# A change to a kernel

A Trainium2 kernel in raw Bass for eight cores. Each change is traced through the code before it is run; then its result is given, and at the end why.

## The inputs

From the reference program:

~~~python
kernel_name = 'mk_rec_standalone_d1_rec_r8_054f4d'
~~~

The reference program's inputs, by name, type and shape, before any split over the cores:

~~~text
r_sequence_ids: int32 [1024, 200]
r_retrieved_indices: int32 [1024, 50]
L0_rec_item_embeddings: float32 [12500, 512]
L0_rec_W_rec: float32 [512, 512]
L0_rec_b_rec: float32 [512]
L0_rec_gate_W: float32 [512, 1024]
L0_rec_gate_b: float32 [512]
L0_rec_proj_W: float32 [12500, 512]
L0_rec_proj_b: float32 [12500]
~~~

## The kernel

This version passes the check below.

~~~python
from contextlib import ExitStack
import concourse.bass as bass
from concourse import mybir
ACT = mybir.ActivationFunctionType
ALU = mybir.AluOpType
F32 = mybir.dt.float32
F32R = mybir.dt.float32r
BF16 = mybir.dt.bfloat16
I32 = mybir.dt.int32
U16 = mybir.dt.uint16
U8 = mybir.dt.uint8
FP8 = mybir.dt.float8e5
P = 128
CORES = 8
BATCH, SEQ, TOPK, ITEMS, HID = 1024, 200, 50, 12500, 512
ROWS = BATCH // CORES
KT = HID // P
HI = -(-(ITEMS + 1) // P)
TILE_HIST, TILE_RETR = SEQ // 2, TOPK // 2
TILE_IDS = TILE_HIST + TILE_RETR
LO_WORDS, HI_WORDS = P // 2, HI // 2
RETR_WEIGHT = 256
FP8_ONE, FP8_RETR_WEIGHT = 0x3C, 0x5C
NO_ITEM = 63 << 8
SIDE, DUP = 4, 4
GROUP_ROWS = 4 * [24] + [16, 8, 4, 4]
GROUP_FIRST = [sum(GROUP_ROWS[:g]) for g in range(len(GROUP_ROWS))]
GROUPS, G = len(GROUP_ROWS), max(GROUP_ROWS)
ONEHOTS = 4
ACT_GROUPS = 4
TABLE_ROWS = 8
TABLE_SPANS = [(g, r, min(r + TABLE_ROWS, GROUP_FIRST[g] + GROUP_ROWS[g]))
               for g in range(GROUPS) for r in range(GROUP_FIRST[g], GROUP_FIRST[g] + GROUP_ROWS[g], TABLE_ROWS)]
TABLES = len(TABLE_SPANS)
TABLE_SLOTS = 3
WARM_UP, BETWEEN, KEEP_BUSY = 31, {0: 4, 1: 4, 2: 4}, 5
NCOL = 512
NBLK = -(-ITEMS // NCOL)
LAST_COLS = ITEMS - (NBLK - 1) * NCOL
BIAS_P, BIAS_N = 125, 100
QUARTERS = 4
QUARTER = P // QUARTERS
BIAS_COLS = NBLK // QUARTERS * NCOL + LAST_COLS
E_UNITS = HI // 2
W_UNITS = NBLK * KT // 2
UNITS = E_UNITS + W_UNITS
RAW, EXTRA, PARTS = 16, 8, 4
TAIL = 2
COUNT_AT = 2
BIAS_STORE, BIAS_LOAD = 20, 36
GATE_AFTER = RAW - 1
EARLY_SPLITS, SPLIT_AT = 1, 1
STAGE = 3
STORES = [sum(i % STAGE == s for i in list(range(NBLK // 2)) + [NBLK // 2 - 1, NBLK // 2]) for s in range(STAGE)]
assert NBLK % QUARTERS == 1 and ROWS == P and TILE_IDS <= P and HI % 2 == 0 and BIAS_P * BIAS_N == ITEMS and TAIL < PARTS
assert SEQ < RETR_WEIGHT and TOPK < RETR_WEIGHT
assert 4 * EXTRA * 2 * HID <= 2 * G * ONEHOTS * 2 * (LO_WORDS + HI_WORDS)
EARLY = (2 * 2 * G * ONEHOTS * (LO_WORDS + HI_WORDS) + 2 * (LO_WORDS + SIDE * HI_WORDS + P + DUP * 2 * ROWS)
         + (2 * 4 + 5 * 2) * 2 * ROWS + 2 * HI * ROWS)
SPARE = EARLY - 4 * (EXTRA * 2 * HID + STAGE * 2 * NCOL + 2 * HID + 5 * KT * ROWS) - 2 * BIAS_COLS
def group_tables(g):
    return [i for i in range(TABLES) if TABLE_SPANS[i][0] == g]
def block_cols(n):
    return NCOL if n < NBLK - 1 else LAST_COLS
def raw_slot(u):
    if u < E_UNITS:
        return u % RAW
    w = (u - E_UNITS) % (RAW + EXTRA)
    return RAW + w if w < EXTRA else (E_UNITS + w - EXTRA) % RAW
def raw_before(u):
    return next((v for v in range(u - 1, -1, -1) if raw_slot(v) == raw_slot(u)), None)
def raw_loads(u):
    return sum(raw_slot(v) == raw_slot(u) for v in range(u + 1))
def load_order():
    order, w = [], E_UNITS
    for u in range(E_UNITS):
        order.append(u)
        if u == GATE_AFTER:
            order.append("gate")
        if u >= RAW + 4 and u % 4 == 0 and w < E_UNITS + EXTRA:
            order.append(w)
            w += 1
    return order + list(range(w, UNITS))
def build(nc, ids, emb, w_rec, b_rec, w_gate, b_gate, w_proj, b_proj, out):
    bias_dram = nc.dram_tensor("bias_dram", (3, ITEMS), BF16, kind="Internal").ap()
    with ExitStack() as ctx:
        def sb(name, shape, dt, stack=ctx):
            return stack.enter_context(nc.sbuf_tensor(name, shape, dt))
        def sem(name):
            return ctx.enter_context(nc.semaphore(name))
        raw = sb("raw", [P, RAW, 2 * HID], F32)
        high = sb("high", [P, PARTS, 2 * HID], F32R)
        low = sb("low", [P, PARTS, 2 * HID], F32R)
        weight = sb("weight", [P, PARTS, 2, 2, ROWS], F32R)
        ident = sb("ident", [P, P], F32)
        ones = sb("ones", [P, P], BF16)
        brec_sb = sb("brec_sb", [P, KT], F32)
        bgate_sb = sb("bgate_sb", [P, KT], F32)
        bias_sb = sb("bias_sb", [P, BIAS_N], F32)
        bias_part = sb("bias_part", [P, 3, BIAS_N], BF16)
        row_i = sb("row_i", [P, 1], I32)
        is_hist = sb("is_hist", [P, 1], F32)
        is_retr = sb("is_retr", [P, 1], F32)
        wrap = sb("wrap", [P, 1], F32)
        bad_hist = sb("bad_hist", [P, 1], F32)
        word_factor = sb("word_factor", [P, 1], F32)
        word_shift = sb("word_shift", [P, 1], F32)
        length = sb("length", [P, 1], F32)
        recip = sb("recip", [P, 1], F32)
        sigmoid_out = sb("sigmoid_out", [P, 1], F32)
        with ExitStack() as early:
            lo_word = sb("lo_word", [P, ONEHOTS, 2 * G, LO_WORDS], U16, early)
            hi_word = sb("hi_word", [P, ONEHOTS, 2 * G // SIDE, HI_WORDS, SIDE], U16, early)
            lo_ramp = sb("lo_ramp", [P, LO_WORDS], U16, early)
            hi_ramp = sb("hi_ramp", [P, HI_WORDS, SIDE], U16, early)
            column = sb("column", [P, P], U16, early)
            lo_runs = sb("lo_runs", [P, 2 * ROWS, DUP], U16, early)
            raw_ids = sb("raw_ids", [P, 2 * ROWS], I32, early)
            from_end = sb("from_end", [P, 2 * ROWS], F32, early)
            no_item = sb("no_item", [P, 2 * ROWS], BF16, early)
            mask = sb("mask", [P, 2, ROWS], BF16, early)
            item = sb("item", [P, 2 * ROWS], U16, early)
            lo_id = sb("lo_id", [P, 2 * ROWS], U16, early)
            hi_id = sb("hi_id", [P, 2 * ROWS], U16, early)
            counts = sb("counts", [P, HI, ROWS], U16, early)
        with ExitStack() as later:
            raw_extra = sb("raw_extra", [P, EXTRA, 2 * HID], F32, later)
            bias_row = sb("bias_row", [P, BIAS_COLS], BF16, later)
            stage = sb("stage", [P, STAGE, 2 * NCOL], F32, later)
            pooled = sb("pooled", [P, HID], F32, later)
            retr = sb("retr", [P, HID], F32, later)
            pooled_t = sb("pooled_t", [P, KT, ROWS], F32, later)
            retr_t = sb("retr_t", [P, KT, ROWS], F32, later)
            user = sb("user", [P, KT, ROWS], F32, later)
            gate = sb("gate", [P, KT, ROWS], F32, later)
            mix = sb("mix", [P, KT, ROWS], F32, later)
            sb("spare", [P, SPARE // 4], F32, later)
            wgate_sb = sb("wgate_sb", [P, 2 * KT, HID], F32, later)
            wrec_sb = sb("wrec_sb", [P, KT, HID], F32, later)
        mix_high, mix_low = (weight[:, slot, :, :, :].rearrange("p t w b -> p (t w) b") for slot in (0, 1))
        psum = ctx.enter_context(nc.psum_tensor("psum", [P, 8, 512], F32))
        hist_sum, retr_sum = psum[:, 0, :], psum[:, 1, :]
        table = psum[:, 2:8, :].rearrange("p (s c) (d n) -> p s (c d) n", s=TABLE_SLOTS, d=TABLE_ROWS // 2)
        valid_count = psum[:, 2, 0:1]
        pooled_turn = psum[:, 2:4, 0:2 * P].rearrange("p h (k b) -> p h k b", k=2)
        retr_turn = psum[:, 4, :].rearrange("p (k b) -> p k b", k=KT)
        user_sum = [psum[:, bank, 0:ROWS] for bank in (5, 6, 7, 0)]
        gate_sum = [psum[:, bank, 0:ROWS] for bank in (1, 2, 3, 4)]
        logits = [psum[:, bank, 0:NCOL] for bank in (5, 6, 7, 0, 1, 2, 3, 4)]
        def raw_of(u):
            s = raw_slot(u)
            return raw[:, s, :] if s < RAW else raw_extra[:, s - RAW, :]
        def width(u):
            return 2 * HID if u < E_UNITS else 2 * block_cols((u - E_UNITS) // 2)
        def cols_of(g):
            return slice(2 * GROUP_FIRST[g], 2 * (GROUP_FIRST[g] + GROUP_ROWS[g]))
        def sets_of(g):
            return 2 * GROUP_ROWS[g] // SIDE
        lo_bytes = lo_word.rearrange("p s c w -> p (s c w)").bitcast(FP8)\
            .rearrange("p (s c v) -> p s c v", s=ONEHOTS, v=P)
        hi_bytes = hi_word.rearrange("p s h j r -> p (s h j r)").bitcast(FP8)\
            .rearrange("p (s h j r c) -> p s h j r c", s=ONEHOTS, h=2 * G // SIDE, r=SIDE, c=2)
        count_bytes = counts.bitcast(U8).rearrange("p h (b c) -> p h c b", c=2)
        ids_loaded = sem("ids_loaded")
        small_loaded = sem("small_loaded")
        raw_loaded = [sem(f"raw_loaded{s}") for s in range(RAW + EXTRA)]
        weights_loaded = sem("weights_loaded")
        bias_stored = sem("bias_stored")
        bias_loaded = sem("bias_loaded")
        stored = [sem(f"stored{s}") for s in range(STAGE)]
        ramps_ready = sem("ramps_ready")
        dve_step = sem("dve_step")
        mask_ready = sem("mask_ready")
        lo_split = sem("lo_split")
        lo_spread = sem("lo_spread")
        hi_compared = sem("hi_compared")
        lo_compared = sem("lo_compared")
        late_hi_ready = sem("late_hi_ready")
        hi_ready = sem("hi_ready")
        lo_ready = sem("lo_ready")
        table_ready = sem("table_ready")
        table_taken = sem("table_taken")
        count_ready = sem("count_ready")
        length_ready = sem("length_ready")
        bias_ready = sem("bias_ready")
        high_ready = sem("high_ready")
        low_ready = sem("low_ready")
        hist_weight_ready = sem("hist_weight_ready")
        retr_weight_ready = sem("retr_weight_ready")
        early_weight_ready = sem("early_weight_ready")
        unit_used = sem("unit_used")
        hist_done = sem("hist_done")
        pooled_ready = sem("pooled_ready")
        pooled_turned = sem("pooled_turned")
        pooled_t_ready = sem("pooled_t_ready")
        retr_ready = sem("retr_ready")
        retr_turned = sem("retr_turned")
        retr_t_ready = sem("retr_t_ready")
        user_done = sem("user_done")
        user_ready = sem("user_ready")
        gate_done = sem("gate_done")
        gate_ready = sem("gate_ready")
        mix_ready = sem("mix_ready")
        block_taken = sem("block_taken")
        block = ctx.enter_context(nc.Block())
        @block.sync
        def _(sp):
            def load_unit(u):
                before = raw_before(u)
                if before is not None:
                    sp.wait_ge(low_ready, before + 1)
                elif raw_slot(u) >= RAW:
                    sp.wait_ge(unit_used, 1)
                src = emb[u] if u < E_UNITS else w_proj[u - E_UNITS]
                sp.dma_start(raw_of(u)[:, 0:width(u)], src[:, 0:width(u)]).then_inc(raw_loaded[raw_slot(u)], 16)
            sp.dma_start(raw_ids[:, :], ids).then_inc(ids_loaded, 16)
            for step in load_order():
                if step == "gate":
                    sp.dma_start(wgate_sb[:, :, :], w_gate).then_inc(weights_loaded, 16)
                    sp.dma_start(wrec_sb[:, :, :], w_rec).then_inc(weights_loaded, 16)
                else:
                    load_unit(step)
                    if step == RAW - 1:
                        sp.dma_start(brec_sb[:, :], b_rec).then_inc(small_loaded, 16)
                        sp.dma_start(bgate_sb[:, :], b_gate).then_inc(small_loaded, 16)
                        sp.dma_start(bias_sb[0:BIAS_P, :], b_proj).then_inc(small_loaded, 16)
        @block.gpsimd
        def _(pool):
            nc.gpsimd.iota(row_i[:, :], pattern=[[0, 1]], base=0, channel_multiplier=1).then_inc(ramps_ready, 1)
            nc.gpsimd.memset(ones[:, :], 1.0).then_inc(ramps_ready, 1)
            nc.gpsimd.iota(hi_ramp[:, :, :], pattern=[[2 * P, HI_WORDS], [0, SIDE]], base=P,
                           channel_multiplier=0).then_inc(ramps_ready, 1)
            nc.gpsimd.iota(lo_ramp[:, :], pattern=[[2, LO_WORDS]], base=1, channel_multiplier=0)\
                .then_inc(ramps_ready, 1)
            nc.gpsimd.iota(column[:, :], pattern=[[1, P]], base=0, channel_multiplier=0).then_inc(ramps_ready, 1)
        @block.scalar
        def _(act):
            def spread_lo(cols):
                nc.scalar.activation(lo_runs[:, cols, :],
                                     lo_id[:, cols].unsqueeze(2).broadcast_to([P, cols.stop - cols.start, DUP]),
                                     ACT.Copy).then_inc(lo_spread, 1)
            def take_table(i):
                _, first, stop = TABLE_SPANS[i]
                act.wait_ge(table_ready, i + 1)
                nc.scalar.activation(
                    counts[:, :, first:stop],
                    table[:, i % TABLE_SLOTS, 0:stop - first, 0:HI].rearrange("p b h -> p h b"),
                    ACT.Copy).then_inc(table_taken, 1)
            def hi_onehots(g):
                act.wait_ge(hi_compared, g + 1)
                words = hi_word[:, g % ONEHOTS, 0:sets_of(g)]
                nc.scalar.activation(words, words, ACT.Relu, scale=word_factor[:, :], bias=word_shift[:, :])\
                    .then_inc(hi_ready, 1)
            def retr_weight(u):
                nc.scalar.activation(weight[:, u % PARTS, :, 1, :], count_bytes[:, 2 * u:2 * u + 2, 1, :],
                                     ACT.Copy).then_inc(retr_weight_ready, 1)
            def split_high(u):
                act.wait_ge(raw_loaded[raw_slot(u)], 16 * raw_loads(u))
                if u >= PARTS:
                    act.wait_ge(unit_used, u - PARTS + 1)
                nc.scalar.activation(high[:, u % PARTS, 0:width(u)], raw_of(u)[:, 0:width(u)],
                                     ACT.Copy).then_inc(high_ready, 1)
            def store_bias():
                act.wait_ge(bias_ready, 1)
                act.dma_start(bias_dram.rearrange("j (p n) -> p j n", p=BIAS_P),
                              bias_part[0:BIAS_P, :, :]).then_inc(bias_stored, 16)
            def load_bias():
                act.wait_ge(bias_stored, 16)
                whole = bias_dram[:, 0:(NBLK - 1) * NCOL].rearrange("j (n c) -> j n c", c=NCOL)
                for r in range(QUARTERS):
                    act.dma_start(bias_row[QUARTER * r:QUARTER * r + 3, 0:NBLK // QUARTERS * NCOL],
                                  whole[:, r::QUARTERS, :]).then_inc(bias_loaded, 16)
                act.dma_start(bias_row[0:3, NBLK // QUARTERS * NCOL:], bias_dram[:, (NBLK - 1) * NCOL:])\
                    .then_inc(bias_loaded, 16)
            def take_logits(n):
                s, half = n // 2 % STAGE, n % 2
                act.wait_ge(unit_used, E_UNITS + (n + 1) * KT // 2)
                if n // 2 >= STAGE and half == 0:
                    act.wait_ge(stored[s], 16 * (n // 2 // STAGE))
                nc.scalar.activation(stage[:, s, half * NCOL:half * NCOL + block_cols(n)], logits[n % 8][:, 0:block_cols(n)],
                                     ACT.Copy).then_inc(block_taken, 1)
            def store(first, blocks):
                s = first // 2 % STAGE
                act.wait_ge(block_taken, first + blocks)
                half, cols = first % 2, sum(block_cols(n) for n in range(first, first + blocks))
                act.dma_start(out[:, first * NCOL:first * NCOL + cols],
                              stage[:, s, half * NCOL:half * NCOL + cols]).then_inc(stored[s], 16)
            act.wait_ge(ramps_ready, 2)
            nc.scalar.activation(sigmoid_out[:, :], ones[:, 0:1], ACT.Sigmoid)
            act.wait_ge(lo_split, 1)
            spread_lo(cols_of(0))
            spread_lo(slice(cols_of(0).stop, 2 * ROWS))
            for g in range(GROUPS):
                if g < ACT_GROUPS:
                    hi_onehots(g)
                if g > 0:
                    for i in group_tables(g - 1):
                        take_table(i)
                if g == SPLIT_AT:
                    for u in range(EARLY_SPLITS):
                        split_high(u)
            for i in group_tables(GROUPS - 1):
                take_table(i)
            act.wait_ge(table_taken, TABLES)
            for u in range(E_UNITS):
                if u >= EARLY_SPLITS:
                    split_high(u)
                    retr_weight(u)
                if u == BIAS_STORE:
                    store_bias()
                if u == BIAS_LOAD:
                    load_bias()
            split_high(E_UNITS)
            split_high(E_UNITS + 1)
            for half in range(2):
                act.wait_ge(pooled_turned, half + 1)
                nc.scalar.activation(pooled_t[:, 2 * half:2 * half + 2, :], pooled_turn[:, half, :, :],
                                     ACT.Copy).then_inc(pooled_t_ready, 1)
            act.wait_ge(unit_used, E_UNITS)
            nc.scalar.activation(retr[:, :], retr_sum, ACT.Copy, scale=1.0 / TOPK).then_inc(retr_ready, 1)
            act.wait_ge(small_loaded, 48)
            for o in range(KT):
                act.wait_ge(user_done, o + 1)
                nc.scalar.activation(user[:, o, :], user_sum[o], ACT.Identity,
                                     bias=brec_sb[:, o:o + 1]).then_inc(user_ready, 1)
                if o == 1:
                    act.wait_ge(retr_turned, 1)
                    nc.scalar.activation(retr_t[:, :, :], retr_turn, ACT.Copy).then_inc(retr_t_ready, 1)
            split_high(E_UNITS + 2)
            split_high(E_UNITS + 3)
            for o in range(KT):
                act.wait_ge(gate_done, o + 1)
                nc.scalar.activation(gate[:, o, :], gate_sum[o], ACT.Sigmoid,
                                     bias=bgate_sb[:, o:o + 1]).then_inc(gate_ready, 1)
            for n in range(NBLK):
                for w in (2 * n + PARTS, 2 * n + PARTS + 1):
                    if w < W_UNITS:
                        split_high(E_UNITS + w)
                    if w == 2 * n + PARTS and n >= 2 and n % 2 == 0 and n < NBLK - 1:
                        store(n - 2, 2)
                take_logits(n)
                if n >= NBLK - 3:
                    store(n, 1)
            for s in range(STAGE):
                act.wait_ge(stored[s], 16 * STORES[s])
        @block.vector
        def _(dve):
            steps = [0]
            def then(ins):
                steps[0] += 1
                ins.then_inc(dve_step, 1)
                dve.wait_ge(dve_step, steps[0])
            def find_items():
                dve.wait_ge(ids_loaded, 16)
                nc.vector.tensor_scalar(from_end[:, :], raw_ids[:, :], 0.0, wrap[:, :], ALU.is_lt, ALU.mult)\
                    .then_inc(dve_step, 1)
                nc.vector.tensor_scalar(no_item[:, :], raw_ids[:, :], 0.0, bad_hist[:, :], ALU.is_equal, ALU.mult)
                steps[0] += 1
                dve.wait_ge(dve_step, steps[0])
                then(nc.vector.scalar_tensor_tensor(raw_ids[:, :], raw_ids[:, :], is_retr[:, :], from_end[:, :],
                                                    ALU.add, ALU.add))
                then(nc.vector.scalar_tensor_tensor(item[:, :], raw_ids[:, :], float(ITEMS), no_item[:, :],
                                                    ALU.min, ALU.max))
            def split_items():
                nc.vector.tensor_scalar(lo_id[:, :], item[:, :], P - 1, None, ALU.bitwise_and).then_inc(lo_split, 1)
                then(nc.vector.tensor_scalar(hi_id[:, :], item[:, :], -P & 0x3FFF, None, ALU.bitwise_and))
            def count_ids():
                nc.vector.tensor_scalar(mask[:, :, :].rearrange("p t (s r) -> p s t r", r=SIDE),
                                        raw_ids[:, :].rearrange("p (s t r) -> p s t r", t=2, r=SIDE),
                                        0.0, None, ALU.not_equal).then_inc(mask_ready, 1)
            def compare_hi(g):
                if g >= ONEHOTS:
                    dve.wait_ge(table_ready, group_tables(g - ONEHOTS)[-1] + 1)
                shape = [P, sets_of(g), HI_WORDS, SIDE]
                ids = hi_id[:, cols_of(g)].rearrange("p (s r) -> p s r", r=SIDE)
                nc.vector.tensor_tensor(hi_word[:, g % ONEHOTS, 0:sets_of(g)],
                                        hi_ramp[:, :, :].unsqueeze(1).broadcast_to(shape),
                                        ids.unsqueeze(2).broadcast_to(shape), ALU.bitwise_xor)\
                    .then_inc(hi_compared, 1)
            def compare_lo(g):
                dve.wait_ge(lo_spread, 1 if g == 0 else 2)
                cols = cols_of(g)
                shape = [P, cols.stop - cols.start, LO_WORDS // DUP, DUP]
                nc.vector.tensor_tensor(
                    lo_word[:, g % ONEHOTS, 0:cols.stop - cols.start, :].rearrange("p c (a b) -> p c a b", b=DUP),
                    lo_ramp[:, :].rearrange("p (a b) -> p a b", b=DUP).unsqueeze(1).broadcast_to(shape),
                    lo_runs[:, cols, :].unsqueeze(2).broadcast_to(shape), ALU.bitwise_xor).then_inc(lo_compared, 1)
            def hi_onehots(g):
                dve.wait_ge(hi_compared, g + 1)
                words = hi_word[:, g % ONEHOTS, 0:sets_of(g)]
                nc.vector.tensor_scalar(words, words, word_factor[:, :], word_shift[:, :], ALU.mult, ALU.add)\
                    .then_inc(late_hi_ready, 1)
            def lo_onehots(g):
                dve.wait_ge(lo_compared, g + 1)
                words = lo_word[:, g % ONEHOTS, 0:2 * GROUP_ROWS[g], :]
                nc.vector.tensor_scalar(words, words, float(-255 * FP8_ONE), float(FP8_ONE << 8), ALU.mult, ALU.add)\
                    .then_inc(lo_ready, 1)
            def hist_weight(u):
                if u >= PARTS:
                    dve.wait_ge(high_ready, u + 1)
                nc.vector.tensor_copy(weight[:, u % PARTS, :, 0, :], count_bytes[:, 2 * u:2 * u + 2, 0, :])\
                    .then_inc(hist_weight_ready, 1)
            def split_low(u):
                dve.wait_ge(high_ready, u + 1)
                nc.vector.tensor_tensor(low[:, u % PARTS, 0:width(u)], raw_of(u)[:, 0:width(u)],
                                        high[:, u % PARTS, 0:width(u)].bitcast(F32), ALU.subtract)\
                    .then_inc(low_ready, 1)
            def split_bias():
                dve.wait_ge(small_loaded, 48)
                whole, parts = bias_sb[0:BIAS_P, :], bias_part[0:BIAS_P, :, :]
                then(nc.vector.tensor_copy(parts[:, 0, :], whole))
                then(nc.vector.tensor_tensor(whole, whole, parts[:, 0, :], ALU.subtract))
                then(nc.vector.tensor_copy(parts[:, 1, :], whole))
                then(nc.vector.tensor_tensor(whole, whole, parts[:, 1, :], ALU.subtract))
                nc.vector.tensor_copy(parts[:, 2, :], whole).then_inc(bias_ready, 1)
            dve.wait_ge(ramps_ready, 1)
            then(nc.vector.tensor_scalar(is_hist[:, :], row_i[:, :], float(TILE_HIST), None, ALU.is_lt))
            then(nc.vector.tensor_scalar(wrap[:, :], is_hist[:, :], float(-ITEMS), float(ITEMS), ALU.mult, ALU.add))
            nc.vector.tensor_scalar(is_retr[:, :], is_hist[:, :], -1.0, 1.0, ALU.mult, ALU.add)
            nc.vector.tensor_scalar(bad_hist[:, :], is_hist[:, :], float(NO_ITEM), None, ALU.mult)
            then(nc.vector.tensor_scalar(word_shift[:, :], is_hist[:, :], float((FP8_ONE - FP8_RETR_WEIGHT) << 8),
                                         float(FP8_RETR_WEIGHT << 8), ALU.mult, ALU.add))
            then(nc.vector.tensor_scalar(word_factor[:, :], word_shift[:, :], -255 / 256 / P, None, ALU.mult))
            find_items()
            split_items()
            dve.wait_ge(ramps_ready, 4)
            compare_hi(0)
            for g in range(GROUPS):
                compare_lo(g)
                if g >= ACT_GROUPS:
                    hi_onehots(g)
                if g + 1 < GROUPS:
                    compare_hi(g + 1)
                lo_onehots(g)
            for u in range(EARLY_SPLITS):
                split_low(u)
            dve.wait_ge(table_taken, TABLES)
            for u in range(E_UNITS):
                hist_weight(u)
                if u < EARLY_SPLITS:
                    nc.vector.tensor_copy(weight[:, u % PARTS, :, 1, :], count_bytes[:, 2 * u:2 * u + 2, 1, :])\
                        .then_inc(early_weight_ready, 1)
                else:
                    split_low(u)
                if u == COUNT_AT:
                    count_ids()
                    dve.wait_ge(ramps_ready, 5)
                    nc.vector.tensor_tensor(ident[:, :], column[:, :], row_i[:, :].broadcast_to([P, P]),
                                            ALU.is_equal)
                if u == COUNT_AT + 4:
                    dve.wait_ge(count_ready, 1)
                    then(nc.vector.tensor_scalar(length[:, :], valid_count, 1.0, None, ALU.max))
                    nc.vector.reciprocal(recip[:, :], length[:, :]).then_inc(length_ready, 1)
                if u == BIAS_STORE - 4:
                    split_bias()
            split_low(E_UNITS)
            split_low(E_UNITS + 1)
            dve.wait_ge(hist_done, 1)
            dve.wait_ge(length_ready, 1)
            for half in range(2):
                cols = slice(half * HID // 2, (half + 1) * HID // 2)
                nc.vector.tensor_scalar(pooled[:, cols], hist_sum[:, cols], recip[:, :], None, ALU.mult)\
                    .then_inc(pooled_ready, 1)
            dve.wait_ge(retr_t_ready, 1)
            for o in range(KT):
                dve.wait_ge(user_ready, o + 1)
                nc.vector.tensor_tensor(mix[:, o, :], user[:, o, :], retr_t[:, o, :], ALU.subtract)\
                    .then_inc(dve_step, 1)
            steps[0] += KT
            split_low(E_UNITS + 2)
            split_low(E_UNITS + 3)
            dve.wait_ge(dve_step, steps[0])
            for o in range(KT):
                dve.wait_ge(gate_ready, o + 1)
                then(nc.vector.tensor_tensor(mix[:, o, :], mix[:, o, :], gate[:, o, :], ALU.mult))
                then(nc.vector.tensor_tensor(mix[:, o, :], mix[:, o, :], retr_t[:, o, :], ALU.add))
                then(nc.vector.tensor_copy(mix_high[:, o, :], mix[:, o, :]))
                nc.vector.tensor_tensor(mix_low[:, o, :], mix[:, o, :], mix_high[:, o, :].bitcast(F32),
                                        ALU.subtract).then_inc(mix_ready, 1)
            for u in range(E_UNITS + PARTS, UNITS):
                split_low(u)
        @block.tensor
        def _(pe):
            def make_tables(g):
                pe.wait_ge(lo_ready, g + 1)
                if g < ACT_GROUPS:
                    pe.wait_ge(hi_ready, g + 1)
                else:
                    pe.wait_ge(late_hi_ready, g - ACT_GROUPS + 1)
                for i in group_tables(g):
                    if i >= TABLE_SLOTS:
                        pe.wait_ge(table_taken, i - TABLE_SLOTS + 1)
                    for row in range(*TABLE_SPANS[i][1:]):
                        b, j = row - GROUP_FIRST[g], row - TABLE_SPANS[i][1]
                        for t in range(2):
                            half, r = 2 * (b // SIDE) + t, b % SIDE
                            last = nc.tensor.matmul(table[:, i % TABLE_SLOTS, j, 0:HI],
                                                    lo_bytes[0:TILE_IDS, g % ONEHOTS, half * SIDE + r, :],
                                                    hi_bytes[0:TILE_IDS, g % ONEHOTS, half, :, r, :],
                                                    start=t == 0, stop=t == 1)
                    last.then_inc(table_ready, 1)
            def sum_unit(u, which):
                if which == 1:
                    if u < EARLY_SPLITS:
                        pe.wait_ge(early_weight_ready, u + 1)
                    else:
                        pe.wait_ge(retr_weight_ready, u - EARLY_SPLITS + 1)
                to = (hist_sum, retr_sum)[which]
                for t in range(2):
                    tile = 2 * u + t
                    for part in (high, low):
                        last = nc.tensor.matmul(
                            to, weight[:, u % PARTS, t, which, :],
                            part[:, u % PARTS, t * HID:(t + 1) * HID],
                            start=tile == 0 and part is high, stop=tile == HI - 1 and part is low)
                return last
            def add_bias(first):
                for n in range(first, min(first + QUARTERS, NBLK)):
                    if n >= len(logits):
                        pe.wait_ge(block_taken, n - len(logits) + 1)
                    rows = slice(QUARTER * (n % QUARTERS), QUARTER * (n % QUARTERS) + 3)
                    col = n // QUARTERS * NCOL
                    nc.tensor.matmul(logits[n % 8][:, 0:block_cols(n)], ones[rows, :],
                                     bias_row[rows, col:col + block_cols(n)], start=True, stop=False)
            def keep_busy(times):
                for _ in range(times):
                    nc.tensor.matmul(hist_sum.rearrange("p (a b) -> p a b", b=P), ones[:, :],
                                     ones[:, :].unsqueeze(1).broadcast_to([P, HID // P, P]), start=True, stop=True)
            pe.wait_ge(ramps_ready, 2)
            keep_busy(WARM_UP)
            for g in range(GROUPS):
                make_tables(g)
                keep_busy(BETWEEN.get(g, 0))
            keep_busy(KEEP_BUSY)
            pe.wait_ge(table_taken, TABLES)
            for u in range(E_UNITS - TAIL):
                pe.wait_ge(low_ready, u + 1)
                pe.wait_ge(hist_weight_ready, u + 1)
                sum_unit(u, 0)
                sum_unit(u, 1).then_inc(unit_used, 1)
                if u == COUNT_AT + 2:
                    pe.wait_ge(mask_ready, 1)
                    nc.tensor.matmul(valid_count, mask[0:TILE_HIST, 0, :], ones[0:TILE_HIST, 0:1], start=True, stop=False)
                    nc.tensor.matmul(valid_count, mask[0:TILE_HIST, 1, :], ones[0:TILE_HIST, 0:1], start=False, stop=True)\
                        .then_inc(count_ready, 1)
            for u in range(E_UNITS - TAIL, E_UNITS):
                pe.wait_ge(low_ready, u + 1)
                pe.wait_ge(hist_weight_ready, u + 1)
                last = sum_unit(u, 0)
            last.then_inc(hist_done, 1)
            for u in range(E_UNITS - TAIL, E_UNITS - 1):
                sum_unit(u, 1).then_inc(unit_used, 1)
            for k in range(KT):
                pe.wait_ge(pooled_ready, k // 2 + 1)
                last = nc.tensor.transpose(pooled_turn[:, k // 2, k % 2, :], pooled[:, k * P:(k + 1) * P], ident[:, :])
                if k % 2 == 1:
                    last.then_inc(pooled_turned, 1)
            sum_unit(E_UNITS - 1, 1).then_inc(unit_used, 1)
            pe.wait_ge(weights_loaded, 32)
            pe.wait_ge(pooled_t_ready, 2)
            for o in range(KT):
                for k in range(KT):
                    last = nc.tensor.matmul(user_sum[o], wrec_sb[:, k, o * P:(o + 1) * P], pooled_t[:, k, :],
                                            start=k == 0, stop=k == KT - 1)
                last.then_inc(user_done, 1)
                if o == 0:
                    pe.wait_ge(retr_ready, 1)
                    for k in range(KT):
                        last = nc.tensor.transpose(retr_turn[:, k, :], retr[:, k * P:(k + 1) * P], ident[:, :])
                    last.then_inc(retr_turned, 1)
            pe.wait_ge(retr_t_ready, 1)
            for o in range(KT):
                for k in range(KT):
                    nc.tensor.matmul(gate_sum[o], wgate_sb[:, KT + k, o * P:(o + 1) * P], retr_t[:, k, :],
                                     start=k == 0, stop=False)
            for o in range(KT):
                for k in range(KT):
                    if o == 0:
                        pe.wait_ge(user_ready, k + 1)
                    last = nc.tensor.matmul(gate_sum[o], wgate_sb[:, k, o * P:(o + 1) * P], user[:, k, :],
                                            start=False, stop=k == KT - 1)
                last.then_inc(gate_done, 1)
            pe.wait_ge(bias_loaded, 16 * (QUARTERS + 1))
            add_bias(0)
            for n in range(NBLK):
                if n % QUARTERS == QUARTERS // 2:
                    add_bias(n + QUARTERS // 2)
                cols, to = block_cols(n), logits[n % 8][:, 0:block_cols(n)]
                for k in range(KT):
                    u, t = E_UNITS + (n * KT + k) // 2, k % 2
                    if n == 0:
                        pe.wait_ge(mix_ready, k + 1)
                    pe.wait_ge(low_ready, u + 1)
                    w_high, w_low = (part[:, u % PARTS, t * cols:(t + 1) * cols] for part in (high, low))
                    nc.tensor.matmul(to, mix_high[:, k, :], w_high, start=False, stop=False)
                    nc.tensor.matmul(to, mix_high[:, k, :], w_low, start=False, stop=False)
                    last = nc.tensor.matmul(to, mix_low[:, k, :], w_high, start=False, stop=k == KT - 1)
                    if t == 1:
                        last.then_inc(unit_used, 1)
def kernel(**inputs):
    import numpy as np
    import concourse.bacc as bacc
    from concourse.bass_utils import run_bass_kernel_spmd
    x = {k: np.asarray(v) for k, v in inputs.items()}
    seq, retr = x["r_sequence_ids"], x["r_retrieved_indices"]
    ids = np.zeros((2, P, BATCH), seq.dtype)
    ids[:, :TILE_HIST] = seq.T.reshape(2, TILE_HIST, BATCH)
    ids[:, TILE_HIST:TILE_IDS] = retr.T.reshape(2, TILE_RETR, BATCH)
    ids = ids.reshape(2, P, CORES, ROWS // SIDE, SIDE).transpose(2, 1, 3, 0, 4).reshape(CORES, P, 2 * ROWS)
    emb = x["L0_rec_item_embeddings"]
    emb_p = np.zeros((HI * P, HID), emb.dtype)
    emb_p[0] = emb[0]
    emb_p[1:1 + ITEMS] = emb
    emb_p = np.ascontiguousarray(emb_p.reshape(E_UNITS, 2, P, HID).transpose(0, 2, 1, 3)).reshape(E_UNITS, P, 2 * HID)
    w_rec = np.ascontiguousarray(x["L0_rec_W_rec"].T.reshape(KT, P, HID).transpose(1, 0, 2))
    w_gate = np.ascontiguousarray(x["L0_rec_gate_W"].T.reshape(2 * KT, P, HID).transpose(1, 0, 2))
    w_t = x["L0_rec_proj_W"].T.reshape(2, 2, P, ITEMS).transpose(0, 2, 1, 3)
    w_proj = np.zeros((W_UNITS, P, 2 * NCOL), w_t.dtype)
    for n in range(NBLK):
        cols = block_cols(n)
        w_proj[2 * n:2 * n + 2, :, :2 * cols] = w_t[..., n * NCOL:n * NCOL + cols].reshape(2, P, 2 * cols)
    shared = {
        "emb": emb_p, "w_rec": w_rec,
        "b_rec": np.ascontiguousarray(x["L0_rec_b_rec"].reshape(KT, P).T), "w_gate": w_gate,
        "b_gate": np.ascontiguousarray(x["L0_rec_gate_b"].reshape(KT, P).T), "w_proj": w_proj,
        "b_proj": np.ascontiguousarray(x["L0_rec_proj_b"].reshape(BIAS_P, BIAS_N)),
    }
    arrays = [{"ids": np.ascontiguousarray(ids[c]), **shared} for c in range(CORES)]
    nc = bacc.Bacc("TRN2", target_bir_lowering=False, num_devices=CORES)
    args = [nc.dram_tensor(n, a.shape, mybir.dt.from_np(a.dtype), kind="ExternalInput").ap()
            for n, a in arrays[0].items()]
    out = nc.dram_tensor("logits", (ROWS, ITEMS), F32, kind="ExternalOutput").ap()
    build(nc, *args, out)
    r = run_bass_kernel_spmd(nc, arrays, core_ids=list(range(CORES)))
    return np.concatenate([r.results[c]["logits"] for c in range(CORES)], axis=0)
~~~

## The check

Each version is built for the chip and then run in the instruction-level simulator with its race detector on. The run must end, and the outputs must be finite and agree with the reference within bounds. A version can fail by a data race, a semaphore race, a deadlock, NaN or inf, wrong values, a read of memory that it has not written, or a refusal by the build. The simulator fills memory that was never written with NaN and refuses most reads of bytes that still belong to an earlier tile. The race detector takes semaphore waits and drains, with what follows from them, as order. Queue order serves between TensorE's matmuls and transposes, except in the row-tile case below; on another engine it does not order a compute instruction's write after an earlier compute instruction's read, whatever the distance. It also counts as data races, when nothing orders them, two engines on one PSUM bank and 32-partition quadrant, reads included; two matmuls from different row tiles of one tiling mode into one bank and quadrant; and two Pool instructions in which different Q7 cores both read or both write the same 16 partitions, the cores being counted from each operand's start partition. A wait on an engine's compute instruction covers its earlier compute instructions. Most reads of SBUF or PSUM bytes last written under another tensor's name are refused, padding included.

## Change 1, to the kernel above

~~~diff
--- before.py
+++ after.py
@@ -37,22 +37,24 @@
 NCOL = 512
 NBLK = -(-ITEMS // NCOL)
 LAST_COLS = ITEMS - (NBLK - 1) * NCOL
-BIAS_P, BIAS_N = 125, 100
 QUARTERS = 4
 QUARTER = P // QUARTERS
 BIAS_COLS = NBLK // QUARTERS * NCOL + LAST_COLS
+BIAS_ROWS = QUARTER * (QUARTERS - 1) + 3
 E_UNITS = HI // 2
 W_UNITS = NBLK * KT // 2
 UNITS = E_UNITS + W_UNITS
 RAW, EXTRA, PARTS = 16, 8, 4
 TAIL = 2
 COUNT_AT = 2
-BIAS_STORE, BIAS_LOAD = 20, 36
+BIAS_LOAD, BIAS_PIECE = 21, 1024
+BIAS_PIECES = NBLK // QUARTERS * NCOL // BIAS_PIECE + 1
+BIAS_CUTS = range(14, 14 + 4 * 2 * BIAS_PIECES, 4)
 GATE_AFTER = RAW - 1
 EARLY_SPLITS, SPLIT_AT = 1, 1
 STAGE = 3
 STORES = [sum(i % STAGE == s for i in list(range(NBLK // 2)) + [NBLK // 2 - 1, NBLK // 2]) for s in range(STAGE)]
-assert NBLK % QUARTERS == 1 and ROWS == P and TILE_IDS <= P and HI % 2 == 0 and BIAS_P * BIAS_N == ITEMS and TAIL < PARTS
+assert NBLK % QUARTERS == 1 and ROWS == P and TILE_IDS <= P and HI % 2 == 0 and TAIL < PARTS
 assert SEQ < RETR_WEIGHT and TOPK < RETR_WEIGHT
 assert 4 * EXTRA * 2 * HID <= 2 * G * ONEHOTS * 2 * (LO_WORDS + HI_WORDS)
 EARLY = (2 * 2 * G * ONEHOTS * (LO_WORDS + HI_WORDS) + 2 * (LO_WORDS + SIDE * HI_WORDS + P + DUP * 2 * ROWS)
@@ -82,7 +84,6 @@
             w += 1
     return order + list(range(w, UNITS))
 def build(nc, ids, emb, w_rec, b_rec, w_gate, b_gate, w_proj, b_proj, out):
-    bias_dram = nc.dram_tensor("bias_dram", (3, ITEMS), BF16, kind="Internal").ap()
     with ExitStack() as ctx:
         def sb(name, shape, dt, stack=ctx):
             return stack.enter_context(nc.sbuf_tensor(name, shape, dt))
@@ -96,8 +97,9 @@
         ones = sb("ones", [P, P], BF16)
         brec_sb = sb("brec_sb", [P, KT], F32)
         bgate_sb = sb("bgate_sb", [P, KT], F32)
-        bias_sb = sb("bias_sb", [P, BIAS_N], F32)
-        bias_part = sb("bias_part", [P, 3, BIAS_N], BF16)
+        row_j = sb("row_j", [P, 1], I32)
+        beyond = sb("beyond", [P, 2], F32)
+        last_bias = sb("last_bias", [P, LAST_COLS], F32)
         row_i = sb("row_i", [P, 1], I32)
         is_hist = sb("is_hist", [P, 1], F32)
         is_retr = sb("is_retr", [P, 1], F32)
@@ -138,6 +140,7 @@
             wgate_sb = sb("wgate_sb", [P, 2 * KT, HID], F32, later)
             wrec_sb = sb("wrec_sb", [P, KT, HID], F32, later)
         mix_high, mix_low = (weight[:, slot, :, :, :].rearrange("p t w b -> p (t w) b") for slot in (0, 1))
+        whole_bias = stage.rearrange("p s c -> p (s c)")
         psum = ctx.enter_context(nc.psum_tensor("psum", [P, 8, 512], F32))
         hist_sum, retr_sum = psum[:, 0, :], psum[:, 1, :]
         table = psum[:, 2:8, :].rearrange("p (s c) (d n) -> p s (c d) n", s=TABLE_SLOTS, d=TABLE_ROWS // 2)
@@ -147,6 +150,13 @@
         user_sum = [psum[:, bank, 0:ROWS] for bank in (5, 6, 7, 0)]
         gate_sum = [psum[:, bank, 0:ROWS] for bank in (1, 2, 3, 4)]
         logits = [psum[:, bank, 0:NCOL] for bank in (5, 6, 7, 0, 1, 2, 3, 4)]
+        def bias_piece(piece):
+            first = piece * BIAS_PIECE
+            if piece < BIAS_PIECES - 1:
+                whole = whole_bias[0:BIAS_ROWS, first:first + BIAS_PIECE]
+            else:
+                whole = last_bias[0:3, :]
+            return bias_row[0:whole.shape[0], first:first + whole.shape[1]], whole
         def raw_of(u):
             s = raw_slot(u)
             return raw[:, s, :] if s < RAW else raw_extra[:, s - RAW, :]
@@ -165,7 +175,10 @@
         small_loaded = sem("small_loaded")
         raw_loaded = [sem(f"raw_loaded{s}") for s in range(RAW + EXTRA)]
         weights_loaded = sem("weights_loaded")
-        bias_stored = sem("bias_stored")
+        ident_ready = sem("ident_ready")
+        bias_cleared = sem("bias_cleared")
+        bias_rounded = sem("bias_rounded")
+        bias_cut = sem("bias_cut")
         bias_loaded = sem("bias_loaded")
         stored = [sem(f"stored{s}") for s in range(STAGE)]
         ramps_ready = sem("ramps_ready")
@@ -182,7 +195,6 @@
         table_taken = sem("table_taken")
         count_ready = sem("count_ready")
         length_ready = sem("length_ready")
-        bias_ready = sem("bias_ready")
         high_ready = sem("high_ready")
         low_ready = sem("low_ready")
         hist_weight_ready = sem("hist_weight_ready")
@@ -213,6 +225,15 @@
                     sp.wait_ge(unit_used, 1)
                 src = emb[u] if u < E_UNITS else w_proj[u - E_UNITS]
                 sp.dma_start(raw_of(u)[:, 0:width(u)], src[:, 0:width(u)]).then_inc(raw_loaded[raw_slot(u)], 16)
+            def load_bias():
+                sp.wait_ge(bias_cleared, 1)
+                blocks = b_proj[0:(NBLK - 1) * NCOL].rearrange("(n c) -> n c", c=NCOL)
+                for r in range(QUARTERS):
+                    of = blocks[r::QUARTERS, :].unsqueeze(0)
+                    sp.dma_start(whole_bias[QUARTER * r:QUARTER * r + 3, :].rearrange("p (n c) -> p n c", c=NCOL),
+                                 of.broadcast_to([3, NBLK // QUARTERS, NCOL])).then_inc(bias_loaded, 16)
+                sp.dma_start(last_bias[0:3, :],
+                             b_proj[(NBLK - 1) * NCOL:].unsqueeze(0).broadcast_to([3, LAST_COLS])).then_inc(bias_loaded, 16)
             sp.dma_start(raw_ids[:, :], ids).then_inc(ids_loaded, 16)
             for step in load_order():
                 if step == "gate":
@@ -220,10 +241,11 @@
                     sp.dma_start(wrec_sb[:, :, :], w_rec).then_inc(weights_loaded, 16)
                 else:
                     load_unit(step)
+                    if step == BIAS_LOAD:
+                        load_bias()
                     if step == RAW - 1:
                         sp.dma_start(brec_sb[:, :], b_rec).then_inc(small_loaded, 16)
                         sp.dma_start(bgate_sb[:, :], b_gate).then_inc(small_loaded, 16)
-                        sp.dma_start(bias_sb[0:BIAS_P, :], b_proj).then_inc(small_loaded, 16)
         @block.gpsimd
         def _(pool):
             nc.gpsimd.iota(row_i[:, :], pattern=[[0, 1]], base=0, channel_multiplier=1).then_inc(ramps_ready, 1)
@@ -233,6 +255,16 @@
             nc.gpsimd.iota(lo_ramp[:, :], pattern=[[2, LO_WORDS]], base=1, channel_multiplier=0)\
                 .then_inc(ramps_ready, 1)
             nc.gpsimd.iota(column[:, :], pattern=[[1, P]], base=0, channel_multiplier=0).then_inc(ramps_ready, 1)
+            pool.wait_ge(unit_used, 1)
+            pool.wait_ge(ident_ready, 1)
+            nc.gpsimd.memset(whole_bias, 0.0).then_inc(bias_cleared, 1)
+            pool.wait_ge(bias_loaded, 16 * (QUARTERS + 1))
+            for part in range(3):
+                for piece in range(BIAS_PIECES):
+                    if part > 0:
+                        pool.wait_ge(bias_cut, BIAS_PIECES * (part - 1) + piece + 1)
+                    rounded, whole = bias_piece(piece)
+                    nc.gpsimd.tensor_copy(rounded, whole).then_inc(bias_rounded, 1)
         @block.scalar
         def _(act):
             def spread_lo(cols):
@@ -260,18 +292,6 @@
                     act.wait_ge(unit_used, u - PARTS + 1)
                 nc.scalar.activation(high[:, u % PARTS, 0:width(u)], raw_of(u)[:, 0:width(u)],
                                      ACT.Copy).then_inc(high_ready, 1)
-            def store_bias():
-                act.wait_ge(bias_ready, 1)
-                act.dma_start(bias_dram.rearrange("j (p n) -> p j n", p=BIAS_P),
-                              bias_part[0:BIAS_P, :, :]).then_inc(bias_stored, 16)
-            def load_bias():
-                act.wait_ge(bias_stored, 16)
-                whole = bias_dram[:, 0:(NBLK - 1) * NCOL].rearrange("j (n c) -> j n c", c=NCOL)
-                for r in range(QUARTERS):
-                    act.dma_start(bias_row[QUARTER * r:QUARTER * r + 3, 0:NBLK // QUARTERS * NCOL],
-                                  whole[:, r::QUARTERS, :]).then_inc(bias_loaded, 16)
-                act.dma_start(bias_row[0:3, NBLK // QUARTERS * NCOL:], bias_dram[:, (NBLK - 1) * NCOL:])\
-                    .then_inc(bias_loaded, 16)
             def take_logits(n):
                 s, half = n // 2 % STAGE, n % 2
                 act.wait_ge(unit_used, E_UNITS + (n + 1) * KT // 2)
@@ -306,10 +326,6 @@
                 if u >= EARLY_SPLITS:
                     split_high(u)
                     retr_weight(u)
-                if u == BIAS_STORE:
-                    store_bias()
-                if u == BIAS_LOAD:
-                    load_bias()
             split_high(E_UNITS)
             split_high(E_UNITS + 1)
             for half in range(2):
@@ -318,7 +334,7 @@
                                      ACT.Copy).then_inc(pooled_t_ready, 1)
             act.wait_ge(unit_used, E_UNITS)
             nc.scalar.activation(retr[:, :], retr_sum, ACT.Copy, scale=1.0 / TOPK).then_inc(retr_ready, 1)
-            act.wait_ge(small_loaded, 48)
+            act.wait_ge(small_loaded, 32)
             for o in range(KT):
                 act.wait_ge(user_done, o + 1)
                 nc.scalar.activation(user[:, o, :], user_sum[o], ACT.Identity,
@@ -405,14 +421,12 @@
                 nc.vector.tensor_tensor(low[:, u % PARTS, 0:width(u)], raw_of(u)[:, 0:width(u)],
                                         high[:, u % PARTS, 0:width(u)].bitcast(F32), ALU.subtract)\
                     .then_inc(low_ready, 1)
-            def split_bias():
-                dve.wait_ge(small_loaded, 48)
-                whole, parts = bias_sb[0:BIAS_P, :], bias_part[0:BIAS_P, :, :]
-                then(nc.vector.tensor_copy(parts[:, 0, :], whole))
-                then(nc.vector.tensor_tensor(whole, whole, parts[:, 0, :], ALU.subtract))
-                then(nc.vector.tensor_copy(parts[:, 1, :], whole))
-                then(nc.vector.tensor_tensor(whole, whole, parts[:, 1, :], ALU.subtract))
-                nc.vector.tensor_copy(parts[:, 2, :], whole).then_inc(bias_ready, 1)
+            def cut_bias(step):
+                part, piece = divmod(step, BIAS_PIECES)
+                dve.wait_ge(bias_rounded, step + 1)
+                rounded, whole = bias_piece(piece)
+                nc.vector.scalar_tensor_tensor(whole, rounded, beyond[0:whole.shape[0], part:part + 1], whole,
+                                               ALU.mult, ALU.add).then_inc(bias_cut, 1)
             dve.wait_ge(ramps_ready, 1)
             then(nc.vector.tensor_scalar(is_hist[:, :], row_i[:, :], float(TILE_HIST), None, ALU.is_lt))
             then(nc.vector.tensor_scalar(wrap[:, :], is_hist[:, :], float(-ITEMS), float(ITEMS), ALU.mult, ALU.add))
@@ -446,13 +460,18 @@
                     count_ids()
                     dve.wait_ge(ramps_ready, 5)
                     nc.vector.tensor_tensor(ident[:, :], column[:, :], row_i[:, :].broadcast_to([P, P]),
-                                            ALU.is_equal)
+                                            ALU.is_equal).then_inc(ident_ready, 1)
                 if u == COUNT_AT + 4:
                     dve.wait_ge(count_ready, 1)
                     then(nc.vector.tensor_scalar(length[:, :], valid_count, 1.0, None, ALU.max))
                     nc.vector.reciprocal(recip[:, :], length[:, :]).then_inc(length_ready, 1)
-                if u == BIAS_STORE - 4:
-                    split_bias()
+                if u == COUNT_AT + 1:
+                    then(nc.vector.tensor_scalar(row_j[:, :], row_i[:, :], QUARTER - 1, None, ALU.bitwise_and))
+                    for part in range(2):
+                        then(nc.vector.tensor_scalar(beyond[:, part:part + 1], row_j[:, :], float(part + 1), -1.0,
+                                                     ALU.is_ge, ALU.mult))
+                if u in BIAS_CUTS:
+                    cut_bias(BIAS_CUTS.index(u))
             split_low(E_UNITS)
             split_low(E_UNITS + 1)
             dve.wait_ge(hist_done, 1)
@@ -515,7 +534,7 @@
                             start=tile == 0 and part is high, stop=tile == HI - 1 and part is low)
                 return last
             def add_bias(first):
-                for n in range(first, min(first + QUARTERS, NBLK)):
+                for n in range(first, first + QUARTERS + (first + QUARTERS == NBLK - 1)):
                     if n >= len(logits):
                         pe.wait_ge(block_taken, n - len(logits) + 1)
                     rows = slice(QUARTER * (n % QUARTERS), QUARTER * (n % QUARTERS) + 3)
@@ -580,10 +599,10 @@
                     last = nc.tensor.matmul(gate_sum[o], wgate_sb[:, k, o * P:(o + 1) * P], user[:, k, :],
                                             start=False, stop=k == KT - 1)
                 last.then_inc(gate_done, 1)
-            pe.wait_ge(bias_loaded, 16 * (QUARTERS + 1))
+            pe.wait_ge(bias_rounded, 3 * BIAS_PIECES)
             add_bias(0)
             for n in range(NBLK):
-                if n % QUARTERS == QUARTERS // 2:
+                if n % QUARTERS == QUARTERS // 2 and n + QUARTERS < NBLK:
                     add_bias(n + QUARTERS // 2)
                 cols, to = block_cols(n), logits[n % 8][:, 0:block_cols(n)]
                 for k in range(KT):
@@ -623,7 +642,7 @@
         "emb": emb_p, "w_rec": w_rec,
         "b_rec": np.ascontiguousarray(x["L0_rec_b_rec"].reshape(KT, P).T), "w_gate": w_gate,
         "b_gate": np.ascontiguousarray(x["L0_rec_gate_b"].reshape(KT, P).T), "w_proj": w_proj,
-        "b_proj": np.ascontiguousarray(x["L0_rec_proj_b"].reshape(BIAS_P, BIAS_N)),
+        "b_proj": np.ascontiguousarray(x["L0_rec_proj_b"]),
     }
     arrays = [{"ids": np.ascontiguousarray(ids[c]), **shared} for c in range(CORES)]
     nc = bacc.Bacc("TRN2", target_bir_lowering=False, num_devices=CORES)
~~~

### Trace

1. The diff in order.
- Constants: BIAS_P, BIAS_N and BIAS_STORE go; BIAS_ROWS, BIAS_PIECE, BIAS_PIECES and BIAS_CUTS arrive, and BIAS_LOAD becomes 21.
- The DRAM scratch `bias_dram`, `bias_sb` and `bias_part` go; `row_j`, `beyond` and `last_bias` arrive.
- `whole_bias` is a view of `stage`; `bias_piece` pairs it with `bias_row`.
- Semaphores `ident_ready`, `bias_cleared`, `bias_rounded` and `bias_cut` replace `bias_stored` and `bias_ready`.
- SP: `load_bias` after unit 21; the `bias_sb` load goes.
- Pool: memset of `whole_bias`, then twelve copies into `bias_row`.
- ACT: bias store and load go; `small_loaded` is waited at 32.
- DVE: `cut_bias`, `row_j`, `beyond` and an increment on `ident`.
- PE: `add_bias` bounds and the wait before it.
- Host: `b_proj` stays flat.

2. Constants. NBLK=25, LAST_COLS=212, HI=98, E_UNITS=49, BIAS_COLS=6*512+212=3284, BIAS_ROWS=99. BIAS_PIECES=3072/1024+1=4. BIAS_CUTS=14,18,...,42, eight values, all below 49. `stage` has 3*1024=3072 columns, exactly 6 blocks of 512. The last piece starts at column 3072, and block 24 reads rows 0:3 from column 24//4*512=3072. The shapes agree.

3. Does the three-way split compute the right parts? Row j of each quarter gets -1 in `beyond[:,0]` for j>=1 and in `beyond[:,1]` for j>=2. Row 0 keeps b and rounds to the high part three times. Row 1 becomes b-high at the first cut and then stays. Row 2 loses the middle part too. Rows between hold the memset zeros. `ones` times the three rows gives the bias. Values are sound if the bytes are.

4. Handshake between Pool and DVE. Copy index 0..3 gives `bias_rounded` 1..4 without `bias_cut`. `cut_bias(0)` waits 1 and raises `bias_cut` to 1; part 1 piece 0 waits `4*0+0+1=1`. Middle trip: step 4 waits `bias_rounded` 5, and part 2 piece 0 waits `bias_cut` 5. Last: step 7 waits 8, and part 2 piece 3 waits 8. PE waits 12. No cycle appears, and each rewrite follows the other engine's read. Pool copies all start at partition 0, so each Q7 core keeps its own partitions; the copies involve SBUF only, which Pool may touch.

5. SP loads. `load_bias` waits `bias_cleared`, which needs `unit_used` 1 and `ident_ready`. Units 0 to 21 are already issued by then, and both events need only units 0 to 2. No deadlock. Five DMAs give 80, equal to 16*(QUARTERS+1), and Pool waits the full count. The removed small load leaves 32, matching ACT's wait.

6. Later use of `stage`. ACT's first `take_logits` waits on `unit_used` 51, after PE has passed `bias_rounded` 12; the last Pool copy follows `bias_cut` 8, so all cuts are done. That reuse is ordered.

7. `add_bias`. Calls at n=0 loop entry cover 0..3, then n=2 covers 4..7, and so on. At n=18, `first`=20 and 20+4=24, so blocks 20..24 are opened; block 24 waits `block_taken` 17, which ACT can reach since block 16's products are issued. At n=22, 26<25 is false, so nothing is repeated. Block 24 is bank 5 and block 20 bank 1; the banks differ.

8. Who still owns the bytes of `stage` when Pool clears it? Previously `stage` was first written by `take_logits`, very late. Sizes summed over the shared region, any padding between tensors left out, early side: lo_word 0..24576 (4*48*64*2), hi_word to 43392 (4*12*49*4*2), lo_ramp to 43520, hi_ramp to 43912, column to 44168, lo_runs to 46216, raw_ids to 47240, from_end to 48264, no_item to 48776, mask to 49288, item to 49800, lo_id to 50312, hi_id to 50824, counts to 75912. Later side, summed the same way: raw_extra 0..32768, bias_row to 39336, stage to 51624. EARLY also sums to 75912, so the code counts the same sizes. The memset thus covers the tail of hi_word, both ramps, column, lo_runs, raw_ids, from_end, no_item, mask, the id buffers and the first 800 bytes of counts.

9. Are those `counts` bytes still needed? At 256 bytes per h, 800 bytes reach h=0..3, units 0 and 1. DVE's `hist_weight(1)` precedes `ident` on its engine. ACT's `retr_weight(1)` precedes `split_high(2)`; DVE's `split_low(2)` waits `high_ready` 3 before `ident`. The check counts a wait on an engine's compute instruction as covering its earlier compute instructions, so `ident_ready` closes these. It also closes column and `count_ids`' read of raw_ids. The one-hot words and ramps are covered by `unit_used` 1, which lies behind all tables.

10. Is `mask` still needed? DVE writes it at u=2 in `count_ids()`, just before `ident`. Its reader is PE, under `if u == COUNT_AT + 2`, so after unit 4: `nc.tensor.matmul(valid_count, mask[0:TILE_HIST, 0, :], ...)` and its partner for index 1. Pool's gate is `pool.wait_ge(unit_used, 1)` and `pool.wait_ge(ident_ready, 1)`. The first says that PE finished unit 0, not unit 4; the second says that DVE wrote `ident`. `count_ready`, the increment after the mask reads, is awaited by DVE at u=6 and never by Pool before the memset.

11. Could any other chain hold the memset back? DVE's `ident` at u=2 has waited only `high_ready` 3, and ACT's splits for units 0..2 need no `unit_used`. PE in turn does not wait `bias_cleared` before reading mask. So `mask`'s bytes on partitions 0..99 have a Pool write and PE reads with nothing between them, in either direction. The Trainium skill's architecture page says engines run in parallel and synchronise only through semaphores.

12. Effect by timing: if the memset lands first, PE would read bytes last written under `stage`, and counts of zero would follow; if later, the values survive but the pair remains unordered.

13. Forecast: the certain fault on every schedule is the unordered pair memset(`whole_bias`) against the two mask matmuls. A refusal for bytes under another name is possible if the memset is early, but ranks second. The remaining handshakes close. A data race is expected.

Verdict before the run: it fails with a data race (chance of passing: 4 in 100).

### Result

The version failed with a data race.

~~~text
RaceCondition: Single-core race (core 0)
READ(mask) without proper synchronization with prior op WRITE(stage) which is Pool instruction #11, but this READ is only synchronized with Pool instructions through #10.
Prior Instruction I-254 :  PL Memset wait:S[ident_ready]>=1 out=[dt.float32@stage_set:[[3072, 128], [1, 3072]]] mode=Const constant=0  update:S[bias_cleared]++1
Current Instruction I-1623 :  PE Matmult wait:S[mask_ready]>=1 out=[dt.float32@psum_set+1024:[[4096, 128], [1, 1]]] in=[dt.bfloat16@ones_set:[[128, 100], [1, 1]], dt.bfloat16@mask_set:[[256, 100], [1, 128]]] start_tensor_calc=True stop_tensor_calc=False tile_size=(128, 128) tile_position=(0, 0) 
~~~

## Trying a fix

Steps 10 and 11 found this fault: Pool instruction #11, the `whole_bias` memset I-254 (WRITE(stage)), is unordered with PE's READ(mask) in I-1623. The memset has to wait for `count_ready`, raised behind both mask matmuls; that also covers `unit_used` 1.

~~~diff
--- before.py
+++ after.py
@@ -256,5 +256,5 @@
                 .then_inc(ramps_ready, 1)
             nc.gpsimd.iota(column[:, :], pattern=[[1, P]], base=0, channel_multiplier=0).then_inc(ramps_ready, 1)
-            pool.wait_ge(unit_used, 1)
+            pool.wait_ge(count_ready, 1)
             pool.wait_ge(ident_ready, 1)
             nc.gpsimd.memset(whole_bias, 0.0).then_inc(bias_cleared, 1)
~~~

`count_ready` follows unit 4 and both mask reads on PE, so it keeps the tables and the reads of `counts` for units 0 and 1 behind the memset's wait as well. Its own inputs need only units 0 to 4, issued before SP waits for `bias_cleared`, so no cycle arises. The remaining risk is a fault hidden by the race: the integer mask for `row_j`, the broadcast DMAs or the bias handshake. None shows in the code. Chance of passing: 88 in 100.

The patched version passed the check.

The run confirms that one replaced wait cures the race; the patched version was not run on a chip. It adds little order beyond the need: the memset can no longer overlap PE's work on units 1 to 4, nor, through `bias_cleared`, can the bias loads overlap units 2 to 4. Unit 1 was already ahead of the bias loads, because SP's load of unit 21 waits for `low_ready` 6, which follows `unit_used` 2. The rest of the change is kept. The code shows no other place to mend: `bias_row` shares its bytes only with `hi_word`. The pass met none of the further faults that the forecast weighed.

## Why change 1 failed

In the first kernel `stage` was first written by `take_logits`, behind `unit_used` 51, which PE raises after the mask matmuls; that wait protected `mask`.

The deciding rule is the one in the Trainium skill's architecture overview, "The Big Picture": engines run in parallel and synchronise only through semaphores. A chip could be harmed (not run): an early memset zeroes `mask`, `valid_count` becomes 0, the clamp makes `length` 1, and the pooled sum is not averaged.

The trace in hindsight. The forecast was right, and by the true cause. Steps 8 and 10 decided it: step 8's sums place `mask` within `stage`, and step 10 places the mask reads after unit 4, where neither of Pool's gates covers them.

Step 11 has false words: "has waited only `high_ready` 3". Before `ident`, DVE has also passed `table_taken` at TABLES and `ramps_ready` 5, among others. None of these depends on the mask matmuls, so the finding stands.

The failing run does not test the second possibility named in step 13, a refusal of bytes under another name; the patched version orders the mask reads before the memset. It passes with the handshake, `stage` reuse and `add_bias` bounds of steps 4, 6 and 7 unchanged, so those doubts are settled for the simulator.

To carry over. When a tensor that shares bytes with earlier ones gets an earlier first write, list every old tensor under its byte span, find each one's last read and last write on every engine, and see that the new write is ordered after them. A semaphore showing that such a tensor was written, or that an earlier unit was used, does not cover a later read.
